# A change to a kernel

A Trainium2 kernel in raw Bass. Each change is traced through the code before it is run; then its result is given, and at the end why.

## The inputs

From the reference program:

~~~python
kernel_name = 'mk_sandwich_d1_jaxref_r4_c8e2fa'
_drawn_inputs = setup_inputs
def setup_inputs(seed: int=0):
    np.random.seed(seed)
    _w = jnp.asarray
    def _L0_attn_setup():
        import jax, jax.numpy as jnp
        import numpy as np
        B, N, D = (2, 512, 256)
        H = 16
        HD = D // H
        ROPE_BASE = 10000.0
        def _rotate_half(t):
            t = t.reshape(*t.shape[:-1], -1, 2)
            x1, x2 = (t[..., 0], t[..., 1])
            return jnp.stack((-x2, x1), axis=-1).reshape(*t.shape[:-2], -1)
        def _apply_rope(t, cos, sin):
            return t * cos + _rotate_half(t) * sin
        key = jax.random.key(seed)
        ks = jax.random.split(key, 5)
        s = 0.02
        return {'x': jax.random.normal(ks[0], (B, N, D), dtype=jnp.float32), 'qkv_w': jax.random.normal(ks[1], (3 * D, D), dtype=jnp.float32) * s, 'qkv_b': jax.random.normal(ks[2], (3 * D,), dtype=jnp.float32) * s, 'proj_w': jax.random.normal(ks[3], (D, D), dtype=jnp.float32) * s, 'proj_b': jax.random.normal(ks[4], (D,), dtype=jnp.float32) * s}
    _L0_attn_in = _L0_attn_setup()
    def _L0_ffn_setup():
        import jax, jax.numpy as jnp
        import numpy as np
        D_MODEL, D_FF, RANK = (256, 1024, 64)
        B, S = (4, 1024)
        key = jax.random.key(seed)
        ks = jax.random.split(key, 7)
        return {'x': jax.random.normal(ks[0], (B, S, D_MODEL), dtype=jnp.float32), 'U1': jax.random.normal(ks[1], (D_MODEL, RANK), dtype=jnp.float32) * 0.02, 'V1': jax.random.normal(ks[2], (RANK, D_FF), dtype=jnp.float32) * 0.02, 'b1': jnp.zeros((D_FF,), dtype=jnp.float32), 'U2': jax.random.normal(ks[3], (D_FF, RANK), dtype=jnp.float32) * 0.02, 'V2': jax.random.normal(ks[4], (RANK, D_MODEL), dtype=jnp.float32) * 0.02, 'b2': jnp.zeros((D_MODEL,), dtype=jnp.float32)}
    _L0_ffn_in = _L0_ffn_setup()
    _d = {'L0_attn_x': _L0_attn_in['x'], 'L0_attn_qkv_w': _L0_attn_in['qkv_w'], 'L0_attn_qkv_b': _L0_attn_in['qkv_b'], 'L0_attn_proj_w': _L0_attn_in['proj_w'], 'L0_attn_proj_b': _L0_attn_in['proj_b'], 'L0_ffn_U1': _L0_ffn_in['U1'], 'L0_ffn_V1': _L0_ffn_in['V1'], 'L0_ffn_b1': _L0_ffn_in['b1'], 'L0_ffn_U2': _L0_ffn_in['U2'], 'L0_ffn_V2': _L0_ffn_in['V2'], 'L0_ffn_b2': _L0_ffn_in['b2']}
    _x0 = _d['L0_attn_x']
    _d['L0_attn_x'] = jax.random.normal(jax.random.fold_in(jax.random.key(seed), 1), (8, 1024, 256), dtype=_x0.dtype)
    del _x0
    return _d
def setup_inputs(seed=0):
    import zlib
    import numpy as np
    out = dict(_drawn_inputs(seed))
    spreads = {'L0_ffn_b1': (0.0, 0.1), 'L0_ffn_b2': (0.0, 0.1)}
    factors = {'L0_ffn_U1': 3.368, 'L0_ffn_V1': 3.797}
    for name, (base, spread) in spreads.items():
        noise = np.random.default_rng([zlib.crc32(name.encode()), seed]).standard_normal(out[name].shape)
        drawn = base * np.exp(spread * noise) if base else spread * noise
        out[name] = jnp.asarray(drawn.astype(out[name].dtype))
    for name, factor in factors.items():
        out[name] = (out[name] * factor).astype(out[name].dtype)
    return out
~~~

## The kernel

This version passes the check below. Parts that the changes do not touch are left out, as marked.

~~~python
import numpy as np
import concourse.bass as bass
from concourse import mybir
from contextlib import ExitStack
class Sig:
    def __init__(self, handle):
        self.h, self.n = handle, 0
    def now(self):
        return self, self.n
class Line:
    def __init__(self):
        self.steps, self.seen = [], {}
    def wait(self, *events):
        for e in events:
            if e is None:
                continue
            sig, value = e
            if value > self.seen.get(id(sig), 0):
                self.seen[id(sig)] = value
                self.steps.append((None, sig, value))
    def do(self, fn, sig=None, inc=1):
        self.steps.append((fn, sig, inc))
        if sig is None:
            return None
        sig.n += inc
        return sig, sig.n
    def run(self, eng):
        for fn, sig, value in self.steps:
            if fn is None:
                eng.wait_ge(sig.h, value)
            else:
                ins = fn(eng)
                if sig is not None:
                    ins.then_inc(sig.h, value)
def block_kernel(nc, x, w_qkv, b_qk, b_v, w_proj, b_proj, u1, v1, b1, u2, v2, b2,
                 tab_cos, tab_sin, tri, eye, out):
    fp32, bf16, fp32r = mybir.dt.float32, mybir.dt.bfloat16, mybir.dt.float32r
    ALU, ACT, AX = mybir.AluOpType, mybir.ActivationFunctionType, mybir.AxisListType
    NB, NT, D, FF, RK = 8, 1024, 256, 1024, 64
    NG = 4 * NB
    TERMS_Q, TERMS_K = (0, 0, 0, 1, 1, 2), (0, 1, 2, 0, 1, 0)
    EPS = 1e-5
    SLOTS = 12
    LAG = 3
    LEAD = 15
    LOAD = 21
    WIDTHS = [(0, 0), (0, 1), (0, 2), (0, 3)] + [(1, j) for j in range(8)]
    MAXES = [(3, 0), (4, 0), (2, 0), (5, 0), (0, 0), (4, 1), (1, 0), (6, 0), (6, 1), (5, 1), (7, 0), (7, 1)]
    STEPS = {(358, 1), (373, 0)} | {(374 + n // 2, 2 * (n % 2)) for n in range(13)} | {
        (t, h) for t in range(386, 400) for h in range(4)}
    FIRST = [(t, 0) for t in range(4)] + [m for m in MAXES if m[0] >= 4]
    split = nc.dram_tensor("split_parts", (2, 3, 2, 16, 16, NT), bf16, kind="Internal").ap()
    mid = nc.dram_tensor("block_mid", (NB * NT, D), fp32, kind="Internal").ap()
# ... lines 54 to 56 left out
    with ExitStack() as ctx:
        used = []
        def sem(name):
            used.append(Sig(ctx.enter_context(nc.semaphore(name))))
            return used[-1]
        with ExitStack() as mem:
            def sb(name, shape, dt=fp32):
                return mem.enter_context(nc.sbuf_tensor(name, shape, dt))
            XH = sb("XH", [128, 4, D])
            XT = sb("XT", [128, 2, NT])
            EO = sb("EO", [128, 4, 512])
            TA = sb("TA", [128, 2, 512])
            TB = sb("TB", [128, 2, 512])
            PARTS = sb("PARTS", [128, 3, 4, 512], bf16)
            WQ = sb("WQ", [128, 2, 768])
            COS = sb("COS", [128, NT])
            SIN = sb("SIN", [128, NT])
            X = [sb("X0", [128, 8, D]), None, sb("X2", [128, 8, D])]
            QK = [None] * 3
            for i in (2, 0, 1):
                QK[i] = sb(f"QK{i}", [99, 2, 4, NT], bf16)
            PB = [sb(f"PB{i}", [128, 4, 512]) for i in range(4)]
            V = [sb(f"V{i}", [128, 8, 16, 17]) for i in range(2)]
            BQ = sb("BQ", [128, 4])
            BQS = sb("BQS", [128, 4])
            BV = sb("BV", [128, 2])
            BVW = sb("BVW", [128, 2, 128])
            TRI = sb("TRI", [128, 512])
            IDB = sb("IDB", [128, 128], bf16)
            ST = sb("ST", [128, 4, 6])
            MV = sb("MV", [128, 4, 2])
            VE = sb("VE", [128, 4])
            RS = sb("RS", [128, 4])
            NM = sb("NM", [128, 4])
            M = [sb(f"M{i}", [128, 4, 8]) for i in range(2)]
            MB = [sb(f"MB{i}", [128, 4, 4]) for i in range(2)]
            NR = sb("NR", [128, 32])
            NS = [sb(f"NS{i}", [128, 96], bf16) for i in range(2)]
            NSROW = [sb(f"NSROW{i}", [96, 128], bf16) for i in range(2)]
            X[1] = sb("X1", [128, 8, D])
            OT = [sb(f"OT{i}", [128, 512]) for i in range(1)]
            AT = sb("AT", [128, 8, D])
            ATT = sb("ATT", [128, 2, 512])
            YS = [sb(f"Y{i}", [128, 4, D]) for i in range(2)]
            WP = sb("WP", [128, 2, D])
            BP = sb("BP", [128, D])
            IDF = sb("IDF", [128, 128])
            HALF = sb("HALF", [128, 4])
            YSTAT = [(sb(f"YST{i}", [128, 4, 6]), sb(f"YMV{i}", [128, 4, 2]), sb(f"YVE{i}", [128, 4]),
                      sb(f"YRS{i}", [128, 4]), sb(f"YNM{i}", [128, 4])) for i in range(2)]
            RC = sb("RC", [128, 4, 4])
        NP = NB
        def sb(name, shape, dt=fp32):
            return ctx.enter_context(nc.sbuf_tensor(name, shape, dt))
        FP = [sb(f"F_P{i}", [128, 512], fp32r) for i in range(4)]
# ... lines 112 to 118 left out
        FIDF = sb("F_IDF", [128, 128])
        FHALF = sb("F_HALF", [128, 8])
        FST = sb("F_ST", [128, 4, 6])
        FMV = sb("F_MV", [128, 4, 2])
        FVE = sb("F_VE", [128, 4])
        FRS = sb("F_RS", [128, 4])
        FNM = sb("F_NM", [128, 4])
        FXT = sb("F_XT", [128, 2, 512])
        FXH = [sb(f"F_XH{i}", [128, 4, D]) for i in range(4)]
        V1S = FXH[3][:, :, :].rearrange("p a d -> p (a d)")
        X1 = [sb(f"F_X{i}", [128, 2, 4, D]) for i in range(3)]
        H = [sb("F_H0", [128, 2, 8, 512])]
        YF = [[sb(f"F_Y{n}{i}", [128, 8] + w) for n, w in (("ST", [6]), ("MV", [2]), ("VE", []), ("RS", []), ("NM", []))]
# ... lines 132 to 134 left out
        FQ = [sb(f"F_Q{i}", [128, 512]) for i in range(2)]
        FY = [sb(f"F_Y{i}", [128, 2, 4, D]) for i in range(2)]
        MX = [ctx.enter_context(nc.psum_tensor(f"MX{i}", [128, 512], fp32)) for i in range(3)]
        SS = [ctx.enter_context(nc.psum_tensor(f"SS{i}", [128, 512], fp32)) for i in range(3)]
        PV = ctx.enter_context(nc.psum_tensor("PV", [128, 512], fp32))
        MI = ctx.enter_context(nc.psum_tensor("MI", [128, 512], fp32))
        TP, PP, QP = MX
        GP, YP = SS, [PV, MI]
        pe, dve, act, pool, sp = (Line() for _ in range(5))
        s_wt = sem("s_weights")
        s_wq, s_tab, s_wp, s_x0, s_ones = sem("s_w_qkv"), sem("s_tables"), sem("s_w_proj"), sem("s_x_first"), sem("s_ones")
        s_x = [sem(f"s_x{i}") for i in range(3)]
        s_cst = sem("s_consts")
        s_pv0 = sem("s_pv_zero")
        s_ln = sem("s_ln")
        s_pow = sem("s_pow")
        s_xh = sem("s_xhat")
        s_mi = sem("s_misc_pe")
        s_mia = sem("s_misc_act")
        s_miv = sem("s_misc_dve")
        s_rope, s_rope0 = sem("s_rope"), sem("s_rope0")
        s_cast, s_cast0 = sem("s_cast"), sem("s_cast0")
        s_out = [sem(f"s_parts{i}") for i in range(2)]
        s_ld = [sem(f"s_load{i}") for i in range(3)]
        s_ld0 = sem("s_load_first")
        s_sh = [sem(f"s_shift{i}") for i in range(3)]
        s_mx = sem("s_max_pe")
        s_mv = sem("s_max_dve")
        s_mc = sem("s_max_chain")
        s_st = sem("s_score_pe")
        s_ex = sem("s_exp")
        s_sel = sem("s_select")
        s_pv = sem("s_pv")
        s_ot = sem("s_out_copy")
        s_y = sem("s_y")
        s_yn = sem("s_ynorm")
        s_pw2 = sem("s_pow2")
        s_res = sem("s_residual")
        s_mid = [sem(f"s_mid{i}") for i in range(2)]
        def dma(dst, src, sig):
            return sp.do(lambda e: e.dma_start(dst, src), sig, 16)
        x_first = []
        for dst, src in ((IDF[:, :], eye), (BQ[:, :], b_qk)):
            ev_eye = dma(dst, src, s_wt)
        x_first.append(dma(X[0][:, 0:4, :], x_rows[0][:, 0:4, :], s_x0))
        ev_wq = dma(WQ[:, :, :], w_qkv.rearrange("(k p) n -> p k n", p=128), s_wq)
        x_first.append(dma(X[0][:, 4:8, :], x_rows[0][:, 4:8, :], s_x[0]))
        for dst, src in ((COS[:, :], tab_cos), (SIN[:, :], tab_sin)):
            ev_tab = dma(dst, src, s_tab)
        for dst, src in ((TRI[:, :], tri), (BV[:, :], b_v), (WP[:, :, :], w_proj.rearrange("(k p) n -> p k n", p=128)),
                         (BP[:, :], b_proj.partition_broadcast(128))):
            ev_w = dma(dst, src, s_wp)
        ev_half = dve.do(lambda e: e.memset(HALF[:, :], -0.5), s_cst)
        ev_one = dve.do(lambda e: e.memset(QK[0][96:99, 1, 0:1, :], 1.0), s_cst)
        pool.wait(ev_half)
        for v in V:
            dve.do(lambda e, v=v: e.memset(v[:, :, :, 16:17], 1.0), s_cst)
        dve.do(lambda e: e.memset(PV[:, :], 0.0), s_pv0)
        dve.wait(ev_eye)
        dve.do(lambda e: e.tensor_copy(IDB[:, :], IDF[:, :]), s_cst)
        dve.do(lambda e: e.tensor_scalar(BQS[:, 0:2], BQ[:, 0:2], 0.25, None, ALU.mult), s_cst)
        ev_c = dve.do(lambda e: e.tensor_copy(BQS[:, 2:4], BQ[:, 2:4]), s_cst)
        act.wait(ev_c)
        pe.wait(ev_eye, ev_c)
        sp.wait(ev_one)
        for q, h0 in zip(QK, (1, 0, 0)):
            ev_ones = dma(q[96:99, 1, h0:4, :], QK[0][96:99, 1, 0:1, :].to_broadcast([3, 4 - h0, NT]), s_ones)
        dma(X[1][:, :, :], x_rows[1], s_x[1])
        ev = {"misc": None,  "mx": [None] * 3, "pb": [None] * 4, "pair": 0}
        def statistics(stat, src, sig, j0):
            for j in (j0, j0 + 1):
                e1 = dve.do(lambda e, j=j: e.bn_stats(stat[:, j, :], src(j)), sig)
            return e1
        def deviation(stats, free, stat, mv, ve, rs, sig, s_pw):
            dve.wait(stats)
            for j in range(4):
                e1 = dve.do(lambda e, j=j: e.bn_aggr(mv[:, j, :], stat[:, j, :]), sig)
            dve.wait(e1)
            e2 = dve.do(lambda e: e.tensor_scalar(ve[:, :], mv[:, :, 1], EPS, None, ALU.add), sig)
            dve.wait(free)
            pool.wait(e2, free)
            return pool.do(lambda e: e.tensor_tensor(rs[:, :], ve[:, :], HALF[:, :], ALU.pow), s_pw)
        v_done = {}
        part_done = {}
        load_done = {}
        xt_free = {}
        def prep(b):
            xb = X[b % 3]
            cell = {}
            def ln(c):
                def stats(j0):
                    def start():
                        dve.wait(x_first[c] if b == 0 else cell["x"])
                        cell["st"] = statistics(ST, lambda j: xb[:, 4 * c + j, :], s_ln, j0)
                    return start, None
                def start():
                    cell["pow"] = deviation(cell["st"], ev.get("xh"), ST, MV, VE, RS, s_ln, s_pow)
                def rows(j0):
                    def start():
                        if j0 == 0:
                            dve.wait(cell["pow"])
                            cell["nm"] = dve.do(lambda e: e.scalar_tensor_tensor(
                                out=NM[:, :], in0=MV[:, :, 0], scalar=-1.0, in1=RS[:, :],
                                op0=ALU.mult, op1=ALU.mult), s_ln)
                        act.wait(cell["nm"], cell.get("xh_free"))
                        for j in (j0, j0 + 1):
                            ev["xh"] = cell["xh"] = act.do(lambda e, j=j: e.activation(
                                XH[:, j, :], xb[:, 4 * c + j, :], ACT.Identity,
                                scale=RS[:, j:j + 1], bias=NM[:, j:j + 1]), s_xh)
                    return start, None
                return stats(0), stats(2), (start, None), rows(0), rows(2)
            def bank():
                n = cell["n"] = cell.get("n", -1) + 1 if b == 0 else 0
                where, key = [(ev, "misc")] + [(ev, ("ss", i)) for i in range(3)] + [(ev["mx"], i) for i in range(3)], n % 7
                store, name = where[key]
                def freed(e):
                    store[name] = e
                    return e
                held = store[name] if name in (0, 1, 2) else store.get(name)
                return ([MI] + SS + MX)[key], held, freed
            def xt(c, k):
                def start():
                    m, free, _ = cell["bank"] = bank()
                    pe.wait(cell["xh"], free)
                    for j in range(4):
                        fn = (lambda e, j=j: e.transpose(m[:, 128 * j:128 * j + 128],
                                                         XH[:, j, 128 * k:128 * k + 128], IDF[:, :]))
                        cell["xh_free"] = pe.do(fn, s_mi if j == 3 else None)
                def finish():
                    act.wait(cell["xh_free"], v_done.get(b - 1))
                    m, _, freed = cell["bank"]
                    cell["xt", c] = freed(act.do(lambda e: e.activation(
                        XT[:, k, 512 * c:512 * c + 512], m[:, :], ACT.Copy), s_mia))
                return start, finish
            def qk(c, m):
                def start():
                    m_, free, _ = cell["bank"] = bank()
                    pe.wait(cell["xt", c], ev_wq, free)
                    for k in range(2):
                        fn = (lambda e, k=k: e.matmul(
                            m_[:, :], WQ[:, k, 128 * m:128 * m + 128], XT[:, k, 512 * c:512 * c + 512],
                            start=(k == 0), stop=(k == 1)))
                        cell["qk"] = pe.do(fn, s_mi if k == 1 else None)
                def finish():
                    act.wait(cell["qk"], ev.get(("eo", m // 2)))
                    m_, _, freed = cell["bank"]
                    cell["eo", m] = freed(act.do(lambda e: e.activation(
                        EO[:, m, :], m_[:, :], ACT.Identity, bias=BQS[:, m:m + 1],
                        scale=0.25 if m < 2 else 1.0), s_mia))
                return start, finish
            def bc(tab, c):
                return tab[:, 512 * c:512 * c + 512].unsqueeze(1).to_broadcast([128, 2, 512])
            def helper(c, p):
                if b == 0 and c != p:
                    return pool, s_rope, (TA, TB)
                if b == 0:
                    return dve, s_rope0, [Y[:, :, :].rearrange("p a d -> p (a d)").rearrange("p (a t) -> p a t", a=2) for Y in YS]
                return pool, s_rope, (TA, TB)
            def rope(c, p, n):
                pair = EO[:, 2 * p:2 * p + 2, :]
                line, sig, (ta, tb) = helper(c, p)
                def start():
                    if n == 0:
                        line.wait(cell["eo", 2 * p], cell["eo", 2 * p + 1], ev.get(("rope", sig)), ev_tab)
                        cell["r"] = line.do(lambda e: e.tensor_tensor(ta[:, :, :], pair, bc(COS, c), ALU.mult), sig)
                    elif n == 1:
                        cell["r"] = line.do(lambda e: e.tensor_tensor(tb[:, :, :], pair, bc(SIN, c), ALU.mult), sig)
                    elif n == 2:
                        line.wait(cell["r"])
                        line.do(lambda e: e.tensor_tensor(EO[:, 2 * p, :], ta[:, 0, :], tb[:, 1, :], ALU.subtract), sig)
                        ev["rope", sig] = cell["rr", p] = line.do(lambda e: e.tensor_tensor(
                            EO[:, 2 * p + 1, :], ta[:, 1, :], tb[:, 0, :], ALU.add), sig)
                return start, None
            def parts(c, p, n):
                pair = EO[:, 2 * p:2 * p + 2, :]
                def part(s):
                    return PARTS[:, s, 2 * p:2 * p + 2, :]
                line, sig, _ = helper(c, p)
                casts = act if b == 0 and line is pool else dve
                def cast(dst):
                    if casts is act:
                        return act.do(lambda e: e.activation(dst, pair, ACT.Copy), s_cast0)
                    return dve.do(lambda e: e.tensor_copy(dst, pair), s_cast)
                def start():
                    if n == 0:
                        casts.wait(cell["rr", p], ev.get(("parts", p)))
                        cell["c", p] = cast(part(0))
                    elif n == 1:
                        line.wait(cell["c", p])
                        cell["c", p] = line.do(lambda e: e.tensor_tensor(pair, pair, part(0), ALU.subtract), sig)
                    elif n == 2:
                        casts.wait(cell["c", p])
                        cell["c", p] = cast(part(1))
                    elif n == 3:
                        line.wait(cell["c", p])
                        ev["eo", p] = cell["c", p] = line.do(
                            lambda e: e.tensor_tensor(part(2), pair, part(1), ALU.subtract), sig)
                    else:
                        sp.wait(cell["c", p], load_done.get(4 * (b - 2) + 3), ev.get(("parts", p)))
                        for s in range(3):
                            for a in range(2):
                                dst = split[b % 2, s, p, :, 8 * a:8 * a + 8, 512 * c:512 * c + 512]
                                ev["parts", p] = part_done[b, p, c] = dma(
                                    dst.rearrange("h f t -> h f t"), PARTS[:, s, 2 * p + a, :], s_out[p])
                return start, None
            def values(j0):
                def start():
                    m_, free, _ = cell["bank"] = bank()
                    pe.wait(cell["xt", 0], cell["xt", 1], free)
                    for j in (j0, j0 + 1):
                        for k in range(2):
                            fn = (lambda e, j=j, k=k: e.matmul(
                                m_[:, 256 * (j - j0):256 * (j - j0) + 256], XT[:, k, 128 * j:128 * j + 128],
                                WQ[:, k, 512:768], start=(k == 0), stop=(k == 1)))
                            cell["v"] = pe.do(fn, s_mi if (j, k) == (j0 + 1, 1) else None)
                    if j0 == 6:
                        v_done[b] = cell["v"]
                def finish():
                    act.wait(cell["v"], ev.get(("pv", b - 2)))
                    m_, _, freed = cell["bank"]
                    ev["v", b] = freed(act.do(lambda e: e.activation(
                        V[b % 2][:, j0:j0 + 2, :, 0:16],
                        m_[:, :].rearrange("p (j h d) -> p j h d", j=2, h=16), ACT.Copy), s_mia))
                return start, finish
            def start_load():
                if b >= 2:
                    sp.wait(ev.get(("res", b - 3)))
                    dma(xb[:, :, :], x_rows[b], s_x[b % 3])
                cell["x"] = s_x[b % 3].now()
            load = (start_load, None)
            l0, l1 = ln(0), ln(1)
            at = [(0, 1, l0[0]), (0, 3, l0[1]), (1, 1, l0[2]), (3, 1, l0[3]), (4, 1, l0[4]), (5, 0, xt(0, 0)),
                  (4, 3, l1[0]), (5, 1, l1[1]), (5, 3, l1[2]), (6, 0, xt(0, 1)), (7, 1, l1[3]), (8, 1, l1[4])]
            for c in range(2):
                z = 17 * c
                at += [(z + 7, 0, qk(c, 0)), (z + 8, 0, qk(c, 1)), (z + 10, 0, qk(c, 2)), (z + 11, 0, qk(c, 3))]
                at += [(z + 9 + n, 1, rope(c, 0, n)) for n in range(3)]
                at += [(z + 13 + n, 1, rope(c, 1, n)) for n in range(3)]
                at += [(z + 13, 3, parts(c, 0, 0)), (z + 17, 3, parts(c, 1, 0)), (z + 16, 1, parts(c, 0, 1)),
                       (z + 18, 1, parts(c, 1, 1)), (z + 18, 3, parts(c, 0, 2)), (z + 19, 1, parts(c, 0, 3)),
                       (z + 20, 3, parts(c, 1, 2)), (z + 21, 1, parts(c, 1, 3)), (z + 21, 3, parts(c, 0, 4)),
                       (z + 23, 3, parts(c, 1, 4))]
            at += [(13, 0, xt(1, 0)), (14, 0, xt(1, 1))]
            at += [(30 + j, 0, values(j)) for j in (0, 2, 4, 6)]
            if b == 0:
                at = [(0, l0[0]), (1, l0[1]), (2, l0[2]), (3, l0[3]), (4, l0[4]), (5, xt(0, 0)), (6, xt(0, 1)),
                      (7, l1[0]), (8, l1[1]), (9, l1[2]), (10, qk(0, 2)), (11, l1[3]), (12, qk(0, 3)), (13, l1[4]),
                      (14, qk(0, 0)), (15, rope(0, 1, 0)), (16, rope(0, 1, 1)), (17, rope(0, 1, 2)), (18, qk(0, 1)),
                      (19, xt(1, 0)), (20, rope(0, 0, 0)), (21, rope(0, 0, 1)), (22, rope(0, 0, 2)), (23, xt(1, 1)),
                      (24, parts(0, 0, 0)), (25, parts(0, 0, 1)), (26, parts(0, 0, 2)), (27, parts(0, 0, 3)),
                      (28, parts(0, 0, 4)), (29, parts(0, 1, 0)), (30, parts(0, 1, 1)), (31, parts(0, 1, 2)),
                      (32, parts(0, 1, 3)), (33, parts(0, 1, 4)), (34, (lambda: load_group(0, 0), None)),
                      (35, qk(1, 0)), (36, qk(1, 1)), (37, values(0)), (38, qk(1, 2)), (39, qk(1, 3)),
                      (40, rope(1, 0, 0)), (41, rope(1, 0, 1)), (42, rope(1, 0, 2)), (43, values(2)),
                      (44, rope(1, 1, 0)), (45, rope(1, 1, 1)), (46, rope(1, 1, 2)),
                      (47, parts(1, 1, 0)), (48, parts(1, 1, 1)), (49, parts(1, 1, 2)), (50, parts(1, 1, 3)),
                      (51, parts(1, 1, 4)), (52, values(4)), (53, parts(1, 0, 0)), (54, parts(1, 0, 1)),
                      (55, parts(1, 0, 2)), (56, parts(1, 0, 3)), (57, parts(1, 0, 4)), (58, values(6)),
                      (59, (lambda: load_group(0, 1), None))]
                return load[0], [(n, 0, u) for n, u in at]
            return load[0], at
        def load_group(g, c=None):
            b, slot = g // 4, g % 3
            h0 = 4 * (g % 4)
            cs = range(2) if c is None else (c,)
            span = slice(0, NT) if c is None else slice(512 * c, 512 * c + 512)
            sp.wait(*(part_done[b, p, i] for p in range(2) for i in cs), ev.get(("qk", g - 3)))
            r = QK[slot]
            sig = s_ld0 if c == 0 else s_ld[slot]
            for t in range(6):
                for which, terms in ((0, TERMS_Q), (1, TERMS_K)):
                    src = split[b % 2, terms[t], which, h0:h0 + 4, :, span].rearrange("h f t -> f h t")
                    dma(r[16 * t:16 * t + 16, which, :, span], src, sig)
            load_done[g, c] = load_done[g] = sig.now()
        max_ev = {}
        shift_done = {}
        def max_piece(g, s, h):
            t, part = (MAXES if g else FIRST)[s]
            r = QK[g % 3]
            i = (48 * g + 4 * s + h) % 3
            k0 = 512 * part if t >= 4 else 0
            n = 512 if (t >= 4 and part == 0) else 128 * (t % 4 + 1)
            diag = t < 4 or part == 1
            pe.wait(load_done[g, 0] if g == 0 and t < 4 else load_done[g], ev["mx"][i])
            e1 = pe.do(lambda e: e.matmul(MX[i][:, 0:n], r[0:96, 0, h, 128 * t:128 * t + 128],
                                          r[0:96, 1, h, k0:k0 + n], start=True, stop=True), s_mx)
            dve.wait(e1, ev.get(("chain", g - 2)))
            acc = MB[g % 2][:, h, t - 4:t - 3] if part else M[g % 2][:, h, t:t + 1]
            if diag:
                ev["mx"][i] = max_ev[g] = dve.do(lambda e: e.tensor_tensor_reduce(
                    MX[i][:, 0:n], MX[i][:, 0:n], TRI[:, 512 - n:512], 1.0, -3.0e38, ALU.add, ALU.max, acc), s_mv)
            else:
                ev["mx"][i] = max_ev[g] = dve.do(lambda e: e.tensor_reduce(acc, MX[i][:, 0:n], AX.X, ALU.max), s_mv)
        def chain(g):
            m, mb, ns, row = M[g % 2], MB[g % 2], NS[g % 2], NSROW[g % 2]
            cell = {}
            flat = m[:, :, :].rearrange("p h t -> p (h t)")
            def start():
                dve.wait(max_ev[g], ev.get(("ns", g - 2)))
                e1 = dve.do(lambda e: e.tensor_tensor(m[:, :, 4:8], m[:, :, 4:8], mb[:, :, :], ALU.max), s_mc)
                dve.wait(e1)
                e1 = dve.do(lambda e: e.tensor_scalar(ns[:, 0:32], flat, -1.0, None, ALU.mult), s_mc)
                dve.wait(e1)
                e1 = ev["chain", g] = dve.do(lambda e: e.scalar_tensor_tensor(
                    out=NR[:, :], in0=flat, scalar=-1.0, in1=ns[:, 0:32], op0=ALU.mult, op1=ALU.subtract), s_mc)
                dve.wait(e1)
                e1 = dve.do(lambda e: e.tensor_copy(ns[:, 32:64], NR[:, :]), s_mc)
                dve.wait(e1)
                cell["ns"] = dve.do(lambda e: e.tensor_tensor(ns[:, 64:96], NR[:, :], ns[:, 32:64], ALU.subtract), s_mc)
            def turn():
                pe.wait(cell["ns"], ev["misc"])
                cell["t"] = ev["ns", g] = pe.do(lambda e: e.transpose(
                    MI[0:96, 0:64].bitcast(bf16), ns[:, :], IDB[:, :]), s_mi)
            def finish():
                act.wait(cell["t"], shift_done.get(g - 2))
                ev["misc"] = e1 = act.do(lambda e: e.activation(row[:, :], MI[0:96, 0:64].bitcast(bf16), ACT.Copy), s_mia)
                sp.wait(e1, ev.get(("qk", g - 3)))
                for s in range(3):
                    shift_done[g] = dma(QK[g % 3][96 + s:97 + s, 0, :, :].rearrange("a h (t p) -> a (h t) p", p=128),
                                        row[32 * s:32 * s + 32, :], s_sh[g % 3])
            return (start, None), (turn, finish)
        st_count = [0]
        def score(g, s, h):
# ... lines 458 to 467 left out
            if s == SLOTS - 1:
                ev["qk", g] = e1
            act.wait(e1, ev["pb"][(SLOTS * g + s) % 4])
            ev["ss", i] = e2 = act.do(lambda e: e.activation(
# ... lines 472 to 479 left out
        def product(g, s):
# ... lines 481 to 493 left out
            if j == 4 * c + 3:
# ... lines 495 to 499 left out
                def start():
                    pe.wait(e2, ev["misc"])
                    for q in range(4):
                        ev["ot", n] = pe.do(lambda e, q=q: e.transpose(
                            MI[:, 128 * q:128 * q + 128], o[:, 128 * q:128 * q + 128], IDF[:, :]),
                            s_mi if q == 3 else None)
                def finish():
                    v4 = MI[:, :].rearrange("p (q h d) -> p q h d", q=4, h=4)
                    dve.wait(ev["ot", n], ev.get(("att", c)))
                    e3 = dve.do(lambda e: e.reciprocal(RC[:, :, :].unsqueeze(3), v4[:, :, :, 16:17]), s_y)
                    dve.wait(e3)
                    h0 = 64 * (g % 4)
                    ev["misc"] = ev["at", b, c] = dve.do(lambda e: e.tensor_tensor(
                        AT[:, 4 * c:4 * c + 4, h0:h0 + 64].rearrange("p q (h d) -> p q h d", h=4),
                        v4[:, :, :, 0:16], RC[:, :, :].unsqueeze(3).to_broadcast([128, 4, 4, 16]), ALU.mult), s_y)
                return start, finish
            return None
        def post(b, c):
            cell = {}
            Y = YS[c]
            ST2, MV2, VE2, RS2, NM2 = YSTAT[c]
            def turn(k):
                def start():
                    pe.wait(ev["at", b, c], ev["misc"])
                    for q in range(4):
                        cell["t"] = pe.do(lambda e, q=q: e.transpose(
                            MI[:, 128 * q:128 * q + 128], AT[:, 4 * c + q, 128 * k:128 * k + 128], IDF[:, :]),
                            s_mi if q == 3 else None)
                    ev["att", c] = cell["t"]
                def finish():
                    act.wait(cell["t"], ev.get("attfree"))
                    ev["misc"] = cell["att"] = act.do(lambda e: e.activation(ATT[:, k, :], MI[:, :], ACT.Copy), s_mia)
                return start, finish
            def proj(q0):
                def start():
                    pe.wait(cell["att"], ev["misc"])
                    for q in (q0, q0 + 1):
                        for k in range(2):
                            cell["p"] = pe.do(lambda e, q=q, k=k: e.matmul(
                                MI[:, 256 * (q - q0):256 * (q - q0) + 256], ATT[:, k, 128 * q:128 * q + 128],
                                WP[:, k, :], start=(k == 0), stop=(k == 1)),
                                s_mi if (q, k) == (q0 + 1, 1) else None)
                    ev["attfree"] = cell["p"]
                def finish():
                    dve.wait(cell["p"], ev.get(("yfree", c)))
                    for q in (q0, q0 + 1):
                        ev["misc"] = cell["y"] = dve.do(lambda e, q=q: e.tensor_tensor(
                            Y[:, q, :], MI[:, 256 * (q - q0):256 * (q - q0) + 256], BP[:, :], ALU.add), s_y)
                return start, finish
            def stats(j0):
                def start():
                    dve.wait(cell["y"])
                    cell["st"] = statistics(ST2, lambda j: Y[:, j, :], s_y, j0)
                return start, None
            def spread():
                cell["pow"] = deviation(cell["st"], ev.get(("yn", c)), ST2, MV2, VE2, RS2, s_y, s_pw2)
            def rows(j0):
                def start():
                    if j0 == 0:
                        dve.wait(cell["pow"])
                        cell["nm"] = dve.do(lambda e: e.scalar_tensor_tensor(
                            out=NM2[:, :], in0=MV2[:, :, 0], scalar=-1.0, in1=RS2[:, :],
                            op0=ALU.mult, op1=ALU.mult), s_y)
                    act.wait(cell["nm"])
                    for j in (j0, j0 + 1):
                        ev["yn", c] = cell["y"] = act.do(lambda e, j=j: e.activation(
                            Y[:, j, :], Y[:, j, :], ACT.Identity,
                            scale=RS2[:, j:j + 1], bias=NM2[:, j:j + 1]), s_yn)
                return start, None
            def residual(j0):
                def start():
                    pool.wait(cell["y"])
                    ev["res", b] = pool.do(lambda e: e.tensor_tensor(
                        Y[:, j0:j0 + 2, :], Y[:, j0:j0 + 2, :], X[b % 3][:, 4 * c + j0:4 * c + j0 + 2, :], ALU.add), s_res)
                    if j0 == 2:
                        sp.wait(ev["res", b], ev.get(("yfree", c)))
                        ev["yfree", c] = ev["mid", b, c] = dma(mid_rows[2 * b + c], Y[:, :, :], s_mid[c])
                return start, None
            z = per * b + (46 if c == 0 else 52)
            return [(z, 2, turn(0)), (z + 1, 2, turn(1)), (z + 3 - c, 2, proj(0)), (z + 4, 2, proj(2)),
                    (z + 5, 1, stats(0)), (z + 5, 3, stats(2)), (z + 6, 1, (spread, None)),
                    (z + 8, 1, rows(0)), (z + 9, 1, rows(2)), (z + 10, 3, residual(0)), (z + 11, 3, residual(2))]
        signals = list(used)
        f_w, f_c = sem("f_weights"), sem("f_consts")
        f_x = [sem(f"f_x{i}") for i in range(5)]
        f_ln, f_pow, f_xh, f_t, f_xt = sem("f_ln"), sem("f_pow"), sem("f_xhat"), sem("f_turn"), sem("f_xt")
        f_u1, f_r, f_s, f_v1, f_g = sem("f_u1"), sem("f_round"), sem("f_rest"), sem("f_v1"), sem("f_gelu")
        f_u2, f_q, f_v2, f_y, f_yn = sem("f_u2"), sem("f_q"), sem("f_v2"), sem("f_y"), sem("f_ynorm")
        f_p2, f_res, f_resv, f_ya = sem("f_pow2"), sem("f_residual"), sem("f_residual_dve"), sem("f_ynorm_act")
        f_o = [sem(f"f_out{i}") for i in range(2)]
        x_ev = {}
        def load_x(i):
            sp.wait(ev["mid", i, 0], ev["mid", i, 1])
            for a in range(2):
                e = dma(X1[i % 5][:, a, :, :], mid_rows[2 * i + a], f_x[i % 5])
            return e
        fe = {}
        def front(i, a):
            n = 2 * i + a
            xs = X1[i % 5]
            cell = {}
            def s0():
                dve.wait(x_ev[i])
                for j in range(4):
                    e1 = dve.do(lambda e, j=j: e.bn_stats(FST[:, j, :], xs[:, a, j, :]), f_ln)
                dve.wait(e1)
                for j in range(4):
                    e1 = dve.do(lambda e, j=j: e.bn_aggr(FMV[:, j, :], FST[:, j, :]), f_ln)
                dve.wait(e1)
                e1 = dve.do(lambda e: e.tensor_scalar(FVE[:, :], FMV[:, :, 1], EPS, None, ALU.add), f_ln)
                pool.wait(e1)
                cell["pow"] = pool.do(lambda e: e.tensor_tensor(FRS[:, :], FVE[:, :], FHALF[:, 0:4], ALU.pow), f_pow)
            def s1():
                dve.wait(cell["pow"])
                e1 = dve.do(lambda e: e.scalar_tensor_tensor(
                    out=FNM[:, :], in0=FMV[:, :, 0], scalar=-1.0, in1=FRS[:, :],
                    op0=ALU.mult, op1=ALU.mult), f_ln)
                dve.wait(e1, fe.get(("t", n - 4)))
                for j in range(4):
                    cell["xh"] = dve.do(lambda e, j=j: e.tensor_scalar(
                        FXH[n % 4][:, j, :], xs[:, a, j, :], FRS[:, j:j + 1], FNM[:, j:j + 1], ALU.mult, ALU.add), f_xh)
            def turn(k):
                def f():
                    pe.wait(cell["xh"], fe.get("xt"))
                    for j in range(4):
                        fe["t"] = fe["t", n] = pe.do(lambda e, j=j: e.transpose(
                            TP[:, 128 * j:128 * j + 128], FXH[n % 4][:, j, 128 * k:128 * k + 128], FIDF[:, :]),
                            f_t if j == 3 else None)
                    act.wait(fe["t"], fe.get("u1"))
                    fe["xt"] = act.do(lambda e: e.activation(FXT[:, k, :], TP[:, :], ACT.Copy), f_xt)
                return f
            def s4():
                pe.wait(fe["xt"], fe.get("pp"))
                for k in range(2):
                    fe["u1"] = pe.do(lambda e, k=k: e.matmul(
                        PP[:, :], U1[:, k, :], FXT[:, k, :], start=(k == 0), stop=(k == 1)), f_u1 if k else None)
                p = FP[n % 4]
                dve.wait(fe["u1"], fe.get(("v1", n - 4)))
                e1 = dve.do(lambda e: e.tensor_copy(p[:, :], PP[:, :]), f_r)
                dve.wait(e1)
                fe["pp"] = fe["p", n] = dve.do(lambda e: e.tensor_tensor(
                    p[64:128, :], PP[64:128, :], p[64:128, :].bitcast(fp32), ALU.subtract), f_s)
            return [s0, s1], [turn(0), turn(1), s4]
        gelus = [0]
        def up(i, a, f):
            n = 2 * i + a
            m = gelus[0] % 3
            gelus[0] += 1
            p = FP[n % 4]
            pe.wait(fe["p", n], fe.get(("g", m)))
            pe.do(lambda e: e.matmul(GP[m][:, :], V1A[:, 128 * f:128 * f + 128], p[:, :], start=True, stop=False))
            e1 = fe["v1", n] = pe.do(lambda e: e.matmul(
                GP[m][:, :], V1B[:, 128 * f:128 * f + 128], p[:, :], start=False, stop=True), f_v1)
            act.wait(e1, fe.get(("u2", i - 2)))
            fe["g", m] = fe["h", i, f] = act.do(lambda e: e.activation(
                H[i % 2][:, a, f, :], GP[m][:, :], ACT.Gelu_apprx_tanh, bias=B1[:, f:f + 1]), f_g)
        def down(i, f):
            pe.wait(fe["h", i, f], fe.get("q"))
            for a in range(2):
                e1 = pe.do(lambda e, a=a: e.matmul(
                    QP[64 * a:64 * a + 64, :], U2[:, f, :], H[i % 2][:, a, f, :], start=(f == 0), stop=(f == 7)),
                    f_u2 if (f, a) == (7, 1) else None)
            if f == 7:
                fe["u2", i] = e1
                act.wait(e1, fe.get(("v2", i - 2)))
                fe["q"] = fe["q", i] = act.do(lambda e: e.activation(FQ[i % 2][:, :], QP[:, :], ACT.Copy), f_q)
        def back(i):
# ... lines 667 to 669 left out
            halves = ((0, 1), (2, 3)) if i == NP - 1 else ((0, 1, 2, 3),)
            def rows(j):
                def f():
                    pe.wait(fe["q", i], fe.get(("yp", j % 2)))
                    e1 = fe["v2", i] = pe.do(lambda e: e.matmul(
                        YP[j % 2][:, :], FQ[i % 2][:, 128 * j:128 * j + 128], V2[:, :], start=True, stop=True), f_v2)
                    dve.wait(e1, fe.get(("o", i - 2)))
                    e1 = fe["yp", j % 2] = dve.do(lambda e: e.tensor_tensor(
                        y[:, :, j, :], YP[j % 2][:, :].rearrange("p (a d) -> p a d", a=2),
                        B2[:, :].unsqueeze(1).to_broadcast([128, 2, D]), ALU.add), f_y)
                    dve.wait(e1)
                    for a in range(2):
                        cell["s"] = dve.do(lambda e, a=a: e.bn_stats(ST2[:, 4 * a + j, :], y[:, a, j, :]), f_yn)
                return f
            def spread(js):
                def f():
                    n = len(js)
                    def part(buf):
                        return buf[:, :].rearrange("p (a j) -> p a j", a=2)[:, :, js[0]:js[0] + n]
# ... lines 689 to 698 left out
                    def shifts():
                        dve.wait(e1)
                        cell["nm"] = dve.do(lambda e: e.scalar_tensor_tensor(
                            out=part(NM2), in0=m[:, :, :, 0], scalar=-1.0, in1=part(RS2),
                            op0=ALU.mult, op1=ALU.mult), f_yn)
# ... lines 704 to 731 left out
            if i < NP - 1:
                js = halves[0]
                return [rows(0), rows(1), rows(2), rows(3), spread(js), norm(js, 0), norm(js, 1)]
            first, second = halves
            return [rows(0), rows(1), spread(first), rows(2), norm(first, 1), norm(first, 0), rows(3),
                    spread(second), norm(second, 1), norm(second, 0)]
        def forward():
            sp.wait(*before(1))
# ... lines 740 to 807 left out
        def plan(t, h, unit):
            jobs.setdefault((t, h), []).append(unit)
# ... lines 810 to 824 left out
        def finish():
            while pending:
                f = pending.pop()
                if f:
                    f()
        def run(unit):
            finish()
            unit[0]()
            pending.append(unit[1])
# ... lines 834 to 839 left out
        def fold():
            pe.wait(ev_bvw, ev_w, ev["misc"])
            for k in range(2):
                fold_done[0] = pe.do(lambda e, k=k: e.matmul(MI[:, 0:D], BVW[:, k, :], WP[:, k, :],
                                                             start=(k == 0), stop=(k == 1)), s_mi if k else None)
        def folded():
            dve.wait(fold_done[0])
            ev["misc"] = dve.do(lambda e: e.tensor_tensor(BP[:, :], MI[:, 0:D], BP[:, :], ALU.add), s_cst)
# ... lines 848 to 853 left out
        def before(slots):
            return snaps[-1 - slots]
# ... lines 856 to 899 left out
def kernel(**inputs):
# ... lines 901 to 904 left out
    H, HD, N = 16, 16, 1024
    def pairs(w):
        return [w.reshape(H, HD // 2, 2, -1)[:, :, p].reshape(128, -1) for p in range(2)]
    w, bias = a["L0_attn_qkv_w"], a["L0_attn_qkv_b"]
    rows = pairs(w[0:256]) + pairs(w[256:512]) + [w[512:768]]
    cols = pairs(bias[0:256]) + pairs(bias[256:512])
    freq = (np.float32(1.0) / np.power(np.float32(10000.0), np.arange(0, HD, 2, dtype=np.float32) / np.float32(HD))).astype(np.float32)
# ... lines 912 to 914 left out
    given = {
        "x": a["L0_attn_x"],
        "w_qkv": np.concatenate(rows, 0).T,
        "b_qk": np.concatenate(cols, 1),
        "b_v": bias[512:768].reshape(2, 128).T,
# ... lines 920 to 927 left out
        "tab_cos": np.tile(np.cos(angle).T.astype(np.float32), (H, 1)),
        "tab_sin": np.tile(np.sin(angle).T.astype(np.float32), (H, 1)),
# ... lines 930 to 933 left out
    for name, v in given.items():
        v = np.ascontiguousarray(v)
        arrays[name] = v
        args.append(nc.dram_tensor(name, v.shape, mybir.dt.from_np(v.dtype), kind="ExternalInput").ap())
    out = nc.dram_tensor("out", (8, 1024, 256), mybir.dt.float32, kind="ExternalOutput").ap()
# ... lines 939 to 942 left out
~~~

## The check

Each version is built for the chip and then run in the instruction-level simulator with its race detector on. The run must end, and the outputs must be finite and agree with the reference within bounds. A version can fail by a data race, a semaphore race, a deadlock, NaN or inf, wrong values, a read of memory that it has not written, or a refusal by the build. The simulator fills memory that was never written with NaN and refuses most reads of bytes that still belong to an earlier tile.

## Change 1, to the kernel above

~~~diff
--- before.py
+++ after.py
@@ -202,9 +202,7 @@
         dma(X[1][:, :, :], x_rows[1], s_x[1])
         ev = {"misc": None,  "mx": [None] * 3, "pb": [None] * 4, "pair": 0}
         def statistics(stat, src, sig, j0):
-            for j in (j0, j0 + 1):
-                e1 = dve.do(lambda e, j=j: e.bn_stats(stat[:, j, :], src(j)), sig)
-            return e1
+            return dve.do(lambda e: e.bn_stats(stat[:, j0, :], src(j0)), sig)
         def deviation(stats, free, stat, mv, ve, rs, sig, s_pw):
             dve.wait(stats)
             for j in range(4):
@@ -237,12 +235,12 @@
                                 out=NM[:, :], in0=MV[:, :, 0], scalar=-1.0, in1=RS[:, :],
                                 op0=ALU.mult, op1=ALU.mult), s_ln)
                         act.wait(cell["nm"], cell.get("xh_free"))
-                        for j in (j0, j0 + 1):
+                        for j in (j0,):
                             ev["xh"] = cell["xh"] = act.do(lambda e, j=j: e.activation(
                                 XH[:, j, :], xb[:, 4 * c + j, :], ACT.Identity,
                                 scale=RS[:, j:j + 1], bias=NM[:, j:j + 1]), s_xh)
                     return start, None
-                return stats(0), stats(2), (start, None), rows(0), rows(2)
+                return [stats(j) for j in range(4)], (start, None), [rows(j) for j in range(4)]
             def bank():
                 n = cell["n"] = cell.get("n", -1) + 1 if b == 0 else 0
                 where, key = [(ev, "misc")] + [(ev, ("ss", i)) for i in range(3)] + [(ev["mx"], i) for i in range(3)], n % 7
@@ -363,8 +361,11 @@
                 cell["x"] = s_x[b % 3].now()
             load = (start_load, None)
             l0, l1 = ln(0), ln(1)
-            at = [(0, 1, l0[0]), (0, 3, l0[1]), (1, 1, l0[2]), (3, 1, l0[3]), (4, 1, l0[4]), (5, 0, xt(0, 0)),
-                  (4, 3, l1[0]), (5, 1, l1[1]), (5, 3, l1[2]), (6, 0, xt(0, 1)), (7, 1, l1[3]), (8, 1, l1[4])]
+            at = [(j // 2, 1 + 2 * (j % 2), l0[0][j]) for j in range(4)] + [(2, 1, l0[1])]
+            at += [(3 + j // 2, 1 + 2 * (j % 2), l0[2][j]) for j in range(4)]
+            at += [(4 + (j + 1) // 2, (1, 3)[(j + 1) % 2], l1[0][j]) for j in range(4)]
+            at += [(5, 0, xt(0, 0)), (6, 0, xt(0, 1)), (6, 3, l1[1])]
+            at += [(8 + j // 2, 1 + 2 * (j % 2), l1[2][j]) for j in range(4)]
             for c in range(2):
                 z = 17 * c
                 at += [(z + 7, 0, qk(c, 0)), (z + 8, 0, qk(c, 1)), (z + 10, 0, qk(c, 2)), (z + 11, 0, qk(c, 3))]
@@ -377,8 +378,9 @@
             at += [(13, 0, xt(1, 0)), (14, 0, xt(1, 1))]
             at += [(30 + j, 0, values(j)) for j in (0, 2, 4, 6)]
             if b == 0:
-                at = [(0, l0[0]), (1, l0[1]), (2, l0[2]), (3, l0[3]), (4, l0[4]), (5, xt(0, 0)), (6, xt(0, 1)),
-                      (7, l1[0]), (8, l1[1]), (9, l1[2]), (10, qk(0, 2)), (11, l1[3]), (12, qk(0, 3)), (13, l1[4]),
+                at = [(0, u) for u in l0[0]] + [(2, l0[1])] + [(3, u) for u in l0[2]] + [(5, xt(0, 0)), (6, xt(0, 1))]
+                at += [(8, u) for u in l1[0]] + [(9, l1[1])] + [(11, u) for u in l1[2]]
+                at += [(10, qk(0, 2)), (12, qk(0, 3)),
                       (14, qk(0, 0)), (15, rope(0, 1, 0)), (16, rope(0, 1, 1)), (17, rope(0, 1, 2)), (18, qk(0, 1)),
                       (19, xt(1, 0)), (20, rope(0, 0, 0)), (21, rope(0, 0, 1)), (22, rope(0, 0, 2)), (23, xt(1, 1)),
                       (24, parts(0, 0, 0)), (25, parts(0, 0, 1)), (26, parts(0, 0, 2)), (27, parts(0, 0, 3)),
@@ -561,7 +563,7 @@
                             out=NM2[:, :], in0=MV2[:, :, 0], scalar=-1.0, in1=RS2[:, :],
                             op0=ALU.mult, op1=ALU.mult), s_y)
                     act.wait(cell["nm"])
-                    for j in (j0, j0 + 1):
+                    for j in (j0,):
                         ev["yn", c] = cell["y"] = act.do(lambda e, j=j: e.activation(
                             Y[:, j, :], Y[:, j, :], ACT.Identity,
                             scale=RS2[:, j:j + 1], bias=NM2[:, j:j + 1]), s_yn)
@@ -577,8 +579,9 @@
                 return start, None
             z = per * b + (46 if c == 0 else 52)
             return [(z, 2, turn(0)), (z + 1, 2, turn(1)), (z + 3 - c, 2, proj(0)), (z + 4, 2, proj(2)),
-                    (z + 5, 1, stats(0)), (z + 5, 3, stats(2)), (z + 6, 1, (spread, None)),
-                    (z + 8, 1, rows(0)), (z + 9, 1, rows(2)), (z + 10, 3, residual(0)), (z + 11, 3, residual(2))]
+                    (z + 6, 3, (spread, None)), (z + 10, 3, residual(0)), (z + 11, 3, residual(2))] + [
+                        (z + 5 + j // 2, 1 + 2 * (j % 2), stats(j)) for j in range(4)] + [
+                        (z + 8 + j // 2, 1 + 2 * (j % 2), rows(j)) for j in range(4)]
         signals = list(used)
         f_w, f_c = sem("f_weights"), sem("f_consts")
         f_x = [sem(f"f_x{i}") for i in range(5)]
~~~

### Trace

1. The hunks, in order.
   - `statistics`: one `bn_stats` on `stat[:, j0, :]` instead of two. Touches ST (`s_ln`) and YST0/YST1 (`s_y`).
   - `ln.rows(j0)`: one activation for one row of XH. `ln` now returns a list of four stats, the deviation unit and a list of four rows.
   - `at` for later batches: new (t, h) places for l0 and l1.
   - `at` for b = 0: new list, with l1 units placed ahead of qk(0, 2) and qk(0, 3).
   - `post.rows(j0)`: one activation per unit, in place on Y.
   - `post`'s return: four stats, four rows, and `spread` moved from (z+6, 1) to (z+6, 3).
   No buffer, PSUM bank, semaphore or shape is added.

2. `statistics` coverage. Callers in `ln` are `[stats(j) for j in range(4)]`, in `post` `stats(j) ... for j in range(4)`. Each writes `stat[:, j, :]` for j = 0, 1, 2, 3, so all four rows are written by somebody. `deviation` reads `stat[:, j, :]` for j = 0..3, after `dve.wait(stats)`, where `stats` is `cell["st"]`, the event of the latest stats unit traced. Correctness now depends on all four stats units being traced before the deviation unit.

3. `ln` for later batches, chunk 0. Stats at `(j // 2, 1 + 2 * (j % 2))`: (0,1), (0,3), (1,1), (1,3). Deviation at (2,1). Rows at (3,1), (3,3), (4,1), (4,3). xt(0,0) at (5,0), which waits `cell["xh"]`, then the event of row 3. Row 0 alone makes `cell["nm"]`, and rows 1 to 3 reuse it. Order is right.

4. `ln`, chunk 1. Stats at `(4 + (j + 1) // 2, (1, 3)[(j + 1) % 2])`: j=0 gives (4,3), j=1 (5,1), j=2 (5,3), j=3 (6,1). Deviation at (6,3), strictly later. Rows at (8,1), (8,3), (9,1), (9,3). xt(1,0) at (13,0). Does the (4,3) stats overwrite ST while chunk 0 still needs it? Chunk 0's four `bn_aggr` ran in the (2,1) unit and `dve.wait(e1)` there waits for them on semaphore `s_ln`. Closed.

5. Do RS and NM of chunk 1 overwrite chunk 0's while ScalarE still reads them? `deviation(cell["st"], ev.get("xh"), ...)` at (6,3) takes `ev["xh"]`, set by chunk 0's row 3 at (4,3). `dve.wait(free)` and `pool.wait(e2, free)` stand before the `pow`, and NM is written after `cell["pow"]`. ScalarE is strict FIFO and the event is the last of the four counts. XH is guarded by `act.wait(cell["nm"], cell.get("xh_free"))`: at (8,1) `xh_free` is the last transpose of xt(0,1) at (6,0). For chunk 0 of a new batch `xh_free` is absent, but `act.wait(cell["xh_free"], ...)` in the earlier batch's `finish` of xt(1,1) has already held ScalarE. Closed.

6. b = 0. Stats all at n = 0, deviation 2, rows 3, xt 5 and 6, then stats 8, deviation 9, rows 11; qk(0,2) at 10 and qk(0,3) at 12 follow in the list. Whether the consumer runs by n or by list position is in unprinted lines. In either order, stats precede deviation, deviation precedes rows, rows precede xt(1,0) at 19, and qk(0,·) needs only `cell["xt", 0]`, made by xt(0,0) and xt(0,1). Ties in n keep list order if the list is walked or bucketed. No printed fault.

7. `post.rows`. Units at (z+8,1), (z+8,3), (z+9,1), (z+9,3); residuals at (z+10,3) and (z+11,3) wait `cell["y"]`, now row 3's activation, which by FIFO follows the other three. All four rows of Y are normalised before the residual. Closed.

8. `post` stats against `spread`. Places by `(z + 5 + j // 2, 1 + 2 * (j % 2), stats(j))`: j=0 (z+5,1), j=1 (z+5,3), j=2 (z+6,1), j=3 (z+6,3). The other entry is `(z + 6, 3, (spread, None))`. Both stats(3) and spread fall in slot (z+6, 3). Which goes first? `plan` does `jobs.setdefault((t, h), []).append(unit)`, so a slot keeps the order of insertion. In the returned list `spread` stands in the first bracket, and stats are concatenated after it with `] + [`. Walked in order, spread is traced before stats(3). The loop that walks the list is not printed; append in list order is the plain reading.

9. Consequence for b = 0, c = 0, z = 46. Stats 0, 1, 2 write YST0 rows 0, 1, 2; `cell["st"]` is stats(2)'s event. Spread then emits `bn_aggr(mv[:, 3, :], stat[:, 3, :])`, reading YST0[:, 3, :]. Who wrote it? YST0 is its own allocation, used only in `post`; the b = 0 rope scratch is YS, not YSTAT. No `memset` touches it. The first `bn_stats` on row 3 comes next in the same slot, after the read. So row 3 is read unwritten: NaN.

10. Does the NaN spread? MV2[:, 3, :] goes to VE2, then `pow` to RS2[:, 3], NM2[:, 3], and then `Y[:, 3, :]` in rows(3), the residual and `mid`, hence the output. From batch 1 on, row 3 would instead use statistics of the preceding batch: finite but wrong. Could this be a race instead? stats(3) follows `dve.wait(e1)` on the four `bn_aggr`, so the late write is ordered after the read. At the next batch, `dve.wait(stats)` names a later `s_y` count than the old stats(3). Every access is ordered; only the order is wrong.

11. Deadlock: the waits name events already traced, since `cell["st"]` exists from stats(2) and `cell["pow"]` from spread before rows at z+8. No cycle. Semaphore counts are taken by `Line.do` and stay consistent.

12. Weighing. The `ln` rearrangements hold. The `post` rearrangement puts spread ahead of stats(3) in one slot, which on every schedule makes the first `bn_aggr` of row 3 consume never-written, NaN-filled bytes. The forecast is NaN on the way, met first in `post(0, 0)`; being named an unwritten read is the near alternative. The remaining doubt is only the unprinted loop that hands the list to `plan`.

Verdict before the run: it produces NaN or inf (chance of passing: 7 in 100).

### Result

The version read memory that it had not written, or went out of bounds.

~~~text
RuntimeError: Attempt to read data for sbuf tensor YST0 (id: 56) accessed memory that's uninitialized
~~~

## Trying a fix

Step 8 found it: `YST0` is post's statistics buffer for c = 0, whose row 3 `spread` reads before `stats(3)` writes it, both at `(z + 6, 3)`. The repair must insert `spread` after the statistics; its place then stays as the change set it.

~~~diff
--- before.py
+++ after.py
@@ -580,6 +580,6 @@
             z = per * b + (46 if c == 0 else 52)
             return [(z, 2, turn(0)), (z + 1, 2, turn(1)), (z + 3 - c, 2, proj(0)), (z + 4, 2, proj(2)),
-                    (z + 6, 3, (spread, None)), (z + 10, 3, residual(0)), (z + 11, 3, residual(2))] + [
-                        (z + 5 + j // 2, 1 + 2 * (j % 2), stats(j)) for j in range(4)] + [
+                    (z + 10, 3, residual(0)), (z + 11, 3, residual(2))] + [
+                        (z + 5 + j // 2, 1 + 2 * (j % 2), stats(j)) for j in range(4)] + [(z + 6, 3, (spread, None))] + [
                         (z + 8 + j // 2, 1 + 2 * (j % 2), rows(j)) for j in range(4)]
         signals = list(used)
~~~

With append order kept in a slot, all four `bn_stats` precede `bn_aggr`, and `cell["st"]` is row 3's event. Rows still start at z + 8, after `cell["pow"]` exists. No buffer or semaphore count changes. The `ln` lists put deviation in a slot of its own, later than its statistics, so they lack this slip. The risk left is the unprinted loop that hands units to `plan`, or a fault in the schedule that the early stop hid. Chance of passing: 90 in 100.

The patched version passed the check.

The pass confirms that `stats(3)` now comes before `spread`; the patched version was not run on a chip. The patch cures the fault and gives up nothing of the change: all splits and the place `(z + 6, 3)` stay. The cause's "must insert `spread` after the statistics" is too strong: a later place before the rows at `z + 8` would do too. The printed `ln` lists need no mending.

## Why change 1 failed

The rule comes from `plan`: `.append(unit)` keeps the insertion order of units at one place (neither the loop that hands the list to `plan` nor the one that runs the jobs is printed). A wait on `cell["st"]` covers only statistics already traced.

Before the change `spread` stood at `(z + 6, 1)`, strictly after `stats(2)` at `(z + 5, 3)`, which wrote rows 2 and 3.

A chip would be harmed too (not run): the first batch would use leftover bytes for row 3.

The trace in hindsight. The cause was right; the predicted outcome was not what the check reported. Steps 8 and 9 decided it, and they hold.

Step 12 is false in "The forecast is NaN on the way, met first": the read itself was refused as uninitialized, before any NaN was reported. The step named that as the near alternative.

Step 6 is false in "qk(0,·) needs only `cell["xt", 0]`": the start has `pe.wait(cell["xt", c], ev_wq, free)` and the finish waits `cell["qk"]` and the `eo` event. The step's point about order stands, since none of these comes from an `l1` unit.

Step 8, and step 6 for ties in `n`, rested on the unprinted walk of the list. The pass of the patched version, in which `spread` keeps its place and only its position in the list moves, bears out the insertion order of step 8. Step 10's stale statistics in later batches were not run.

To carry over. When units are split and rescheduled by (time, place), compute every unit's slot and look for a consumer whose slot comes before its producer's or is the same; in a shared slot the order of insertion decides, and a wait on the latest traced event does not cover a producer traced later.
